# A change to a kernel

A Trainium2 kernel in raw Bass for eight cores. Each change is traced through the code before it is run; then its result is given, and at the end why.

## The inputs

From the reference program:

~~~python
kernel_name = 'mk_seq_postln_d1_jaxref_r8_698a29'
_drawn_inputs = setup_inputs
def setup_inputs(seed: int=0):
    np.random.seed(seed)
    _w = jnp.asarray
    def _L0_attn_setup():
        import jax, jax.numpy as jnp
        import numpy as np
        B, L = (4, 256)
        D_MODEL, D_INNER, D_STATE, DT_RANK, D_CONV = (128, 256, 16, 64, 4)
        key = jax.random.key(seed)
        ks = jax.random.split(key, 10)
        s = lambda k, shape, sc: jax.random.normal(k, shape, dtype=jnp.float32) * sc
        return {'x': s(ks[0], (B, L, D_MODEL), 1.0), 'W_in': s(ks[1], (2 * D_INNER, D_MODEL), D_MODEL ** (-0.5)), 'conv_w': s(ks[2], (D_INNER, D_CONV), D_CONV ** (-0.5)), 'conv_b': s(ks[3], (D_INNER,), 0.02), 'A_log': jnp.log(jnp.arange(1, D_STATE + 1, dtype=jnp.float32)), 'D': jnp.ones((D_INNER,), dtype=jnp.float32), 'W_x': s(ks[4], (DT_RANK + 2 * D_STATE, D_INNER), D_INNER ** (-0.5)), 'W_dt': s(ks[5], (D_INNER, DT_RANK), DT_RANK ** (-0.5)), 'b_dt': s(ks[6], (D_INNER,), 0.02) - 4.0, 'W_out': s(ks[7], (D_MODEL, D_INNER), D_INNER ** (-0.5))}
    _L0_attn_in = _L0_attn_setup()
    def _L0_ffn_setup():
        import jax, jax.numpy as jnp
        import numpy as np
        E = 8
        K = 2
        D = 128
        P = 512
        key = jax.random.key(seed)
        ks = jax.random.split(key, 8)
        s = lambda fan_in: 1.0 / np.sqrt(fan_in)
        x = jax.random.normal(ks[0], (2, 256, D), dtype=jnp.float32)
        W1 = jax.random.normal(ks[1], (E, D, P), dtype=jnp.float32) * s(D)
        b1 = jax.random.normal(ks[2], (E, P), dtype=jnp.float32) * 0.01
        W2 = jax.random.normal(ks[3], (E, P, D), dtype=jnp.float32) * s(P)
        b2 = jax.random.normal(ks[4], (E, D), dtype=jnp.float32) * 0.01
        Wr = jax.random.normal(ks[5], (D, E), dtype=jnp.float32) * s(D)
        br = jax.random.normal(ks[6], (E,), dtype=jnp.float32) * 0.01
        return {'x': x, 'W1': W1, 'b1': b1, 'W2': W2, 'b2': b2, 'Wr': Wr, 'br': br}
    _L0_ffn_in = _L0_ffn_setup()
    _d = {'L0_attn_x': _L0_attn_in['x'], 'L0_attn_W_in': _L0_attn_in['W_in'], 'L0_attn_conv_w': _L0_attn_in['conv_w'], 'L0_attn_conv_b': _L0_attn_in['conv_b'], 'L0_attn_A_log': _L0_attn_in['A_log'], 'L0_attn_D': _L0_attn_in['D'], 'L0_attn_W_x': _L0_attn_in['W_x'], 'L0_attn_W_dt': _L0_attn_in['W_dt'], 'L0_attn_b_dt': _L0_attn_in['b_dt'], 'L0_attn_W_out': _L0_attn_in['W_out'], 'L0_ffn_W1': _L0_ffn_in['W1'], 'L0_ffn_b1': _L0_ffn_in['b1'], 'L0_ffn_W2': _L0_ffn_in['W2'], 'L0_ffn_b2': _L0_ffn_in['b2'], 'L0_ffn_Wr': _L0_ffn_in['Wr'], 'L0_ffn_br': _L0_ffn_in['br']}
    _x0 = _d['L0_attn_x']
    _d['L0_attn_x'] = jax.random.normal(jax.random.fold_in(jax.random.key(seed), 1), (4, 1024, 128), dtype=_x0.dtype)
    del _x0
    return _d
def setup_inputs(seed=0):
    import zlib
    import numpy as np
    out = dict(_drawn_inputs(seed))
    spreads = {'L0_attn_D': (1.0, 0.2)}
    factors = {'L0_attn_b_dt': 64.0,
     'L0_ffn_b1': 8.0,
     'L0_ffn_b2': 8.0,
     'L0_attn_W_x': 8.0,
     'L0_attn_W_dt': 8.0,
     'L0_attn_A_log': 8.0}
    for name, (base, spread) in spreads.items():
        noise = np.random.default_rng([zlib.crc32(name.encode()), seed]).standard_normal(out[name].shape)
        drawn = base * np.exp(spread * noise) if base else spread * noise
        out[name] = jnp.asarray(drawn.astype(out[name].dtype))
    for name, factor in factors.items():
        out[name] = (out[name] * factor).astype(out[name].dtype)
    return out
~~~

## The kernel

This version passes the check below. Parts that the changes do not touch are left out, as marked.

~~~python
from contextlib import ExitStack
import numpy as np
import concourse.bass as bass
from concourse import mybir
F32 = mybir.dt.float32
F32R = mybir.dt.float32r
ALU = mybir.AluOpType
ACT = mybir.ActivationFunctionType
AX_X = mybir.AxisListType.X
CORES = 8
P = 128
EPS = 1e-5
def mamba_moe_half(nc, xt, w_in_in, mats_in, wdt_in, vec_in, b2_in, w1_in, w2_in, out):
    DM, HALF = xt.shape[1:]
    TOKENS = 2 * HALF
    DI = wdt_in.shape[1]
    DH = DI // P
    RK = wdt_in.shape[0] - 1
    NS = (P - RK) // 4
    NE, PF = 2 * w1_in.shape[0], w1_in.shape[3]
    NC = PF // P
    TILES = HALF // P
    CHUNKS = 2
    TC = HALF // CHUNKS
    NT = TC // P
# ... lines 26 to 30 left out
    for name, width in widths:
        at[name] = slice(col, col + width)
        col += width
    NV = col
    NP = NS // 2
    PAIRS = CHUNKS * NP
    EF_RING, ABAR_RING, RING = 5, 6, 2
    Q = P // 2
    DG = DI // Q
    PAIR = DG * TC
    EXPERTS_HELD = 4
    HIDDEN = EXPERTS_HELD * NC
    FFN_AHEAD = 3
# ... lines 44 to 51 left out
    def sem(name):
        return ctx.enter_context(nc.semaphore(name))
    with ctx:
        mats = sb("mats", [P, 2 * DH + 2, P])
        wx, wout, ident, later_t = mats[:, 0:DH], mats[:, DH:2 * DH], mats[:, 2 * DH], mats[:, 2 * DH + 1]
# ... lines 57 to 65 left out
        a_exp, a_neg = sb("a_exp", [P, NS + NP]), sb("a_neg", [P, NS + NP])
# ... lines 67 to 73 left out
        gate = sb("gate", [P, DH, HALF])
# ... lines 75 to 78 left out
        h = [sb(f"h{i}", [P, DG, TC]) for i in range(RING)]
        hc = [sb(f"hc{i}", [P, DG, TC]) for i in range(RING)]
        carry = [sb(f"carry{c}", [P, NP, DG]) for c in range(CHUNKS)]
        h0_rows = [sb(f"h0_rows{i}", [P, DI]) for i in range(2)]
        gated_y = sb("gated_y", [P, DH, TC])
        x1 = sb("x1", [P, TILES, DM])
        w2_lo_late = sb("w2_lo_late", [P, NE // 2, NC, DM], F32R)
        x1t_hi, x1t_lo = ([sb(f"{n}{c}", [P, TC], F32R) for c in range(CHUNKS)] for n in ("x1t_hi", "x1t_lo"))
# ... lines 87 to 94 left out
        route_rows, b2_rows = sb("route_rows", [NE, TC]), sb("b2_rows", [NE, DM])
        weight = sb("weight", [P, NE, TC])
        weighted = [sb(f"weighted{i}", [P, TC]) for i in range(2)]
        total = [sb(f"total{i}", [P, TC]) for i in range(2)]
        w2 = sb("w2", [P, NE, NC, DM], scope=before_ctx)
        hidden = sb("hidden", [P, HIDDEN, TC], scope=before_ctx)
# ... lines 101 to 105 left out
        hidden_lo_ring = sb("hidden_lo", [P, HIDDEN, TC], F32R)
# ... lines 107 to 114 left out
        h_flat, hc_flat = (ring[1][:].rearrange("p g t -> p (g t)") for ring in (h, hc))
# ... lines 116 to 119 left out
        abar_of = [by_group(abar[:, n % ABAR_RING]) for n in range(PAIRS - 1)] + [by_group(ef_room[-1][:])]
        dt_after = h[0][:].rearrange("p g t -> p (g t)")[:, 0:2 * DI].rearrange("p (c d) -> p c d", c=2)
        b_warm_rows = gated_y[RK:RK + NS].rearrange("p i t -> p (i t)")
# ... lines 123 to 127 left out
        hidden_hi = hidden_hi_room[:, 0:EXPERTS_HELD, 0:NC * TC].rearrange("p e (c t) -> p e c t", c=NC)
        hidden_lo = hidden_lo_ring[:].rearrange("p (e c) t -> p e c t", c=NC)
        AB, C = ps("AB", [P, 2048]), ps("C", [P, 1024])
        A, B = AB[:, 0:1024], AB[:, 1024:2048]
# ... lines 132 to 139 left out
        b_rows, c_rows, drive = banks[0][:, 0:TC], banks[0][:, TC:2 * TC], by_group(B)
        h0_turn_bank = [banks[i][:, DI:DI + DG] for i in (7, 1)]
        h0_rows_bank = [banks[i][:, 0:DI] for i in (7, 1)]
        ysum_bank = banks[6]
# ... lines 144 to 146 left out
        attn_bank = [(banks[7], banks[0])[c][:, 0:TC] for c in range(CHUNKS)]
        x1t_bank = [(banks[1], banks[0])[c][:, 0:TC] for c in range(CHUNKS)]
        score_bank = [(banks[7], banks[0])[c][:, TC:TC + NT * NE] for c in range(CHUNKS)]
        route_bank = [(banks[1], banks[0])[c][0:NE, 0:TC] for c in range(CHUNKS)]
        sum_bank = banks[0][:, 0:TC]
        bias_bank = banks[1][:, TC:2 * TC]
        route_dram = nc.dram_tensor("route_scratch", (NE, TC), F32, kind="Internal").ap()
        w_xr_loaded, w_z_loaded = sem("w_xr_loaded"), sem("w_z_loaded")
        xw_loaded, xm_loaded, vec_loaded = sem("xw_loaded"), sem("xm_loaded"), sem("vec_loaded")
        mats_loaded, wdt_loaded, w1_loaded = sem("mats_loaded"), sem("wdt_loaded"), [sem(f"w1_loaded{i}") for i in range(4)]
        w2_loaded, b2_loaded = sem("w2_loaded"), sem("b2_loaded")
        dt_crossed, u_crossed = ([sem(f"{n}_crossed{c}") for c in range(CHUNKS)] for n in ("dt", "u"))
        dt_own, u_own, dt_own_moved = sem("dt_own"), [sem(f"u_own{c}") for c in range(CHUNKS)], sem("dt_own_moved")
        warmup_set, dve_set, pool_set, wr_split, select_set, picks_set, d_diag_ready, h0_cleared = (
            sem("warmup_set"), sem("dve_set"), sem("pool_set"), sem("wr_split"), sem("select_set"), sem("picks_set"),
            sem("d_diag_ready"), sem("h0_cleared"))
        xr_ready, conv_begun, conv_step = sem("xr_ready"), sem("conv_begun"), sem("conv_step")
        tapped_ready, pool_conv_step, last_ready, last_tapped = (
            sem("tapped_ready"), sem("pool_conv_step"), sem("last_ready"), sem("last_tapped"))
        xs_ready, z_ready, gate_ready = sem("xs_ready"), sem("z_ready"), sem("gate_ready")
        xdbl_w_ready, b_warm_ready, warm_copied, b_rows_copied = (
            sem("xdbl_w_ready"), sem("b_warm_ready"), sem("warm_copied"), sem("b_rows_copied"))
        xdbl_m_ready, main_copied, bc_ready = sem("xdbl_m_ready"), sem("main_copied"), sem("bc_ready")
        v_w_ready, v_m_ready, xst_ready = sem("v_w_ready"), sem("v_m_ready"), sem("xst_ready")
        late_summed, bc_rounded = sem("late_summed"), sem("bc_rounded")
        dt_w_ready, dt_m_ready, u_w_ready = sem("dt_w_ready"), sem("dt_m_ready"), sem("u_w_ready")
        a_exp_ready, a_ready, later_ready = sem("a_exp_ready"), sem("a_ready"), sem("later_ready")
        e_ready, f_dve, f_pool, h0_turned = sem("e_ready"), sem("f_dve"), sem("f_pool"), sem("h0_turned")
# ... lines 175 to 180 stand in the diff
        ln1_step, ln1_pow, ln1_done = sem("ln1_step"), sem("ln1_pow"), sem("ln1_done")
        ln2_step, ln2_pow, ln2_done = sem("ln2_step"), sem("ln2_pow"), sem("ln2_done")
        x1t_ready, x1t_hi_done, x1t_lo_done = sem("x1t_ready"), sem("x1t_hi_done"), sem("x1t_lo_done")
        score_ready, router_step, router_exp, route_turned, route_copied = (
            sem("score_ready"), sem("router_step"), sem("router_exp"), sem("route_turned"), sem("route_copied"))
        route_stored = sem("route_stored")
        weight_loaded = [sem(f"weight_loaded{i}") for i in range(4)]
        w1_hi_done, w1_split = sem("w1_hi_done"), sem("w1_split")
        w2_hi_done, w2_split = [sem(f"w2_hi_done{k}") for k in range(NE // 2)], [sem(f"w2_split{k}") for k in range(NE // 2)]
        hidden_hi_act, hidden_hi_dve, hidden_split = sem("hidden_hi_act"), sem("hidden_hi_dve"), sem("hidden_split")
        w1_ready, gelu_done, y_ready, y_taken, ffn_added = (
            sem("w1_ready"), sem("gelu_done"), sem("y_ready"), sem("y_taken"), sem("ffn_added"))
        bias_ready, bias_taken, term_weighed = sem("bias_ready"), sem("bias_taken"), sem("term_weighed")
        sum_ready, out_stored = sem("sum_ready"), sem("out_stored")
        def half_of(ring, e, j):
            return ring[:, e % EXPERTS_HELD, j * NC // 2:(j + 1) * NC // 2]
        def late_half(e, j):
            return wide_late[(2 * e + j) % 4].rearrange("p (c t) -> p c t", c=NC // 2)
        def hidden_room_free(engine, e):
            engine.wait_ge(scan_done, PAIRS)
            engine.wait_ge(y_ready, NE + e - EXPERTS_HELD + 1)
        TERMS = NE + 1
        def tokens(c):
            return slice(c * TC, (c + 1) * TC)
        def tiles(c):
            return slice(c * NT, (c + 1) * NT)
        LATE, EARLY = slice(TILES // 2, TILES), slice(0, TILES // 2)
# ... lines 208 to 214 left out
        def half_of_channels(j):
            return slice(j * Q, (j + 1) * Q)
        def over_groups(rows):
            return rows.unsqueeze(1).to_broadcast([P, DG, TC])
        block = ctx.enter_context(nc.Block())
        @block.sync
        def _(sp):
# ... lines 222 to 228 left out
            def cross_dt(c):
                sp.wait_ge(dt_m_ready, c + 1)
                for j in range(2):
                    sp.dma_start(dt_both[half_of_channels(1 - j), j::2, tokens(c)],
                                 dt_m[half_of_channels(j), :, tokens(c)]).then_inc(dt_crossed[c], 16)
            def cross_u(c):
                for j in range(2):
                    sp.wait_ge(u_own[c], j + 1)
                    sp.dma_start(u_both[half_of_channels(1 - j), j::2, tokens(c)],
                                 u_both[half_of_channels(j), j::2, tokens(c)]).then_inc(u_crossed[c], 16)
# ... lines 239 to 241 left out
            for j in range(2):
                sp.dma_start(dt_both[half_of_channels(j), j::2, tokens(1)],
                             dt_m[half_of_channels(j), :, tokens(1)]).then_inc(dt_own_moved, 16)
# ... lines 245 to 248 left out
            sp.wait_ge(route_copied, CHUNKS)
# ... lines 250 to 255 left out
            sp.dma_start(out[0:TC].rearrange("(t p) c -> p t c", p=P), x1[:, tiles(0), :]).then_inc(out_stored, 16)
            sp.wait_ge(ln2_done, CHUNKS)
            sp.dma_start(out[(CHUNKS - 1) * TC:].rearrange("(t p) c -> p t c", p=P),
                         x1[:, tiles(CHUNKS - 1), :]).then_inc(out_stored, 16)
            sp.wait_ge(out_stored, 16 * CHUNKS)
        @block.gpsimd
        def _(pool):
# ... lines 263 to 268 left out
            def over_partitions(rows):
                return rows.unsqueeze(2).to_broadcast([P, 2 * NS, Q])
            def rest_of_w1(k):
                two = slice(2 * k, 2 * k + 2)
                pool.wait_ge(w1_hi_done, k + 1)
                pool.tensor_tensor(w1_lo[:, two], w1_raw[:, two], w1_hi[:, two].bitcast(F32), ALU.subtract).then_inc(w1_split, 1)
            def decay_rates():
                pool.wait_ge(vec_loaded, 16)
                pool.wait_ge(pool_set, 4)
                pool.tensor_tensor(a_exp[:], euler[:, 0:1].to_broadcast([P, NS + NP]), alog, ALU.pow).then_inc(a_exp_ready, 1)
                pool.wait_ge(a_exp_ready, 1)
                pool.tensor_scalar(a_neg[:], a_exp[:], -1.0, None, ALU.mult).then_inc(a_ready, 1)
            def conv_by_pool():
                i = channels_of(BY_POOL)
                pool.wait_ge(last_ready, 1)
                for back in range(1, TAPS):
                    pool.tensor_scalar(tapped[:, back - 1, 0:back], last_kept[:, TAPS - 1 - back:], conv_w[:, i, TAPS - 1 - back:TAPS - back],
                                       None, ALU.mult).then_inc(last_tapped, 1)
                pool.wait_ge(last_tapped, TAPS - 1)
                pool.wait_ge(conv_begun, BY_POOL + 1)
                for back in range(1, TAPS):
# ... lines 290 to 292 left out
                    pool.tensor_tensor(xs_m[:, i], xs_m[:, i], tapped[:, back - 1], ALU.add).then_inc(pool_conv_step, 1)
            def own_dt():
                pool.wait_ge(u_own[0], 2)
                for j in range(2):
                    p = half_of_channels(j)
                    pool.tensor_copy(dt_both[p, j::2, tokens(0)], dt_m[p, :, tokens(0)]).then_inc(dt_own, 1)
            def own_u():
                pool.wait_ge(dt_m_ready, 2)
                pool.wait_ge(xs_ready, 2 * DH)
                for j in range(2):
                    p = half_of_channels(j)
                    pool.tensor_tensor(u_both[p, j::2, tokens(1)], dt_m[p, :, tokens(1)], xs_m[p, :, tokens(1)],
                                       ALU.mult).then_inc(u_own[1], 1)
            def d_row(i):
                pool.tensor_scalar(d_diag[:, i, :], ident, d_skip[:, i:i + 1], None, ALU.mult).then_inc(d_diag_ready, 1)
# ... lines 308 to 310 left out
            pool.tensor_tensor(select[:], over_partitions(ident[:, RK:RK + 2 * NS]), over_partitions(ident[:, RK + 2 * NS:P]),
                               ALU.add).then_inc(select_set, 1)
# ... lines 313 to 319 left out
            for s in range(BY_DVE, NS):
                pool.wait_ge(e_ready, s + BY_DVE + 1)
                pool.tensor_tensor(ef[s % EF_RING][:], ef[s % EF_RING][:], u_w[:], ALU.mult).then_inc(f_pool, 1)
            def power(step, value, done, v, r):
                pool.wait_ge(step, value)
                pool.tensor_tensor(r[:], v[:], minus_half[:], ALU.pow).then_inc(done, 1)
            def route_exp(c):
                pool.wait_ge(router_step, ROUTER_STEPS * c + 3)
                pool.tensor_tensor(e_below[:], euler[:], below[:], ALU.pow).then_inc(router_exp, 1)
            def add_term(m):
                pool.wait_ge(term_weighed, m + 1)
                if m == 0:
                    pool.tensor_tensor(total[0][:], x1[:, tiles(0), :].rearrange("p t d -> p (t d)"), weighted[0][:],
                                       ALU.add).then_inc(ffn_added, 1)
# ... lines 334 to 343 stand in the diff
                if 2 * k < NE // 2:
                    pool.wait_ge(y_ready, 2 * k + 2)
                pool.tensor_tensor(w2_lo[k], w2[:, 2 * k:2 * k + 2], w2_hi[k].bitcast(F32), ALU.subtract).then_inc(w2_split[k], 1)
            LN = 2 * NT + 1
            rest_of_w1(0)
            rest_of_w1(1)
            rest_of_w1(2)
            rest_of_w1(3)
            power(ln1_step, LN, ln1_pow, vareps, rstd)
            rest_of_w2(2)
            route_exp(0)
            pool.wait_ge(router_step, ROUTER_STEPS)
            rest_of_w2(3)
            add_term(0)
            add_term(1)
            add_term(2)
            rest_of_w2(0)
            add_term(3)
            add_term(4)
            rest_of_w2(1)
            add_term(5)
            add_term(6)
            power(ln1_step, 2 * LN, ln1_pow, vareps, rstd)
# ... lines 367 to 376 stand in the diff
        def _(act):
            act.dma_start(vec[:], vec_in).then_inc(vec_loaded, 16)
            act.preload_act_table(ACT.Silu)
            def conv_begin(k):
                dst = xs_w if k < DH else xs_m[:]
                i = channels_of(k)
                act.wait_ge(xr_ready, k + 1)
                act.activation(dst[:, i, :], xr_bank[k], ACT.Identity, bias=conv_b[:, i:i + 1],
                               scale=conv_w[:, i, TAPS - 1:TAPS]).then_inc(conv_begun, 1)
            def silu_x(k):
# ... lines 387 to 401 left out
            def gate_z(i):
                act.wait_ge(z_ready, i + 1)
                act.activation(gate[:, i, :], z_bank[i], ACT.Silu).then_inc(gate_ready, 1)
# ... lines 405 to 423 left out
            for k, half in enumerate((LATE, EARLY)):
                act.wait_ge(v_w_ready, k + 1)
                act.activation(dt_w[:, half], vw_bank[:, half], ACT.Softplus).then_inc(dt_w_ready, 1)
            for c in range(CHUNKS):
                act.wait_ge(v_m_ready, c + 1)
                act.activation(dt_m[:, :, tokens(c)], vm_bank[c], ACT.Softplus).then_inc(dt_m_ready, 1)
# ... lines 430 to 434 left out
            def decay(n):
                c, k = divmod(n, NP)
                act.wait_ge(dt_crossed[c], 16 * 2)
                act.wait_ge(*((dt_own, 2) if c == 0 else (dt_own_moved, 16 * 2)))
                if n == PAIRS - 1:
# ... lines 440 to 442 left out
                act.activation(abar_of[n], dt_both[:, :, tokens(c)], ACT.Exp,
# ... lines 444 to 449 left out
            def carry_out(k):
                act.wait_ge(scan_done, k + 1)
                act.copy(carry[1][:, k, :], h[k % RING][:, :, TC - 1]).then_inc(carried, 1)
# ... lines 453 to 456 left out
            for s in range(BY_DVE):
                for k, half in enumerate((LATE, EARLY)):
# ... lines 459 to 464 left out
            for k in range(NP):
# ... lines 466 to 480 left out
            for n in range(NP + 1, PAIRS - 2):
                decay(n)
                if n == NP + 1:
                    carry_out(NP - 1)
            decay(PAIRS - 2)
            decay(PAIRS - 1)
# ... lines 487 to 490 left out
            def x1_hi(c):
                act.wait_ge(x1t_ready, c + 1)
                act.copy(x1t_hi[c][:], x1t_bank[c]).then_inc(x1t_hi_done, 1)
# ... lines 494 to 496 left out
            def weigh_term(m):
                if m == 1:
                    act.wait_ge(bias_ready, 1)
                    act.copy(weighted[1][:], bias_bank).then_inc(term_weighed, 1)
# ... lines 501 to 504 left out
                if m > 1:
                    act.wait_ge(ffn_added, m - 1)
                for t in range(NT):
                    w = slice(t * P, (t + 1) * P)
                    ins = act.activation(weighted[m % 2][:, w], y_of[e][:, w], ACT.Copy, scale=route[:, t, e:e + 1])
                ins.then_inc(term_weighed, 1)
            def gelus(c):
                for pair in range(NE * NC // 2):
# ... lines 513 to 522 left out
                    if E < EXPERTS_HELD:
                        act.wait_ge(w1_split, E + 1)
                    if c == 0 and E * NC >= HIDDEN:
                        act.wait_ge(y_ready, E - EXPERTS_HELD + 1)
                    for i in range(2):
                        before = wide[G % 2][:, i * TC:(i + 1) * TC] if c == 0 else late_half(e, j)[:, i]
# ... lines 529 to 545 left out
        def _(dve):
# ... lines 547 to 550 left out
            def conv_taps(k):
# ... lines 552 to 557 left out
                for back in range(1, TAPS):
# ... lines 559 to 561 left out
                    kept = slice(back, HALF) if k < DH else slice(0, HALF)
                    behind = xr_bank[k][:, 0:HALF - back] if k < DH else xr_back(i, back)
                    ins = dve.scalar_tensor_tensor(out=dst[:, i, kept], in0=behind, scalar=tap, in1=dst[:, i, kept],
                                                   op0=ALU.mult, op1=ALU.add)
# ... lines 566 to 573 left out
            dve.tensor_tensor(fold[:], ident[:, 0:Q], ident[:, Q:P], ALU.add).then_inc(picks_set, 1)
            dve.tensor_reduce(turn_pick[:], ident.rearrange("p (t r) -> p r t", t=TILES)[:, 0:2, :], AX_X, ALU.add).then_inc(picks_set, 1)
            def u_of_warm(k, half):
                dve.wait_ge(dt_w_ready, k + 1)
                dve.tensor_tensor(u_w[:, half], xst_bank[:, half], dt_w[:, half], ALU.mult).then_inc(u_w_ready, 1)
            lo = slice(RK + 2 * NS, P)
# ... lines 580 to 585 left out
            dve.tensor_tensor(dt_after[:, 1], dt_w[:, TILES - 2], dt_w[:, TILES - 1], ALU.add).then_inc(late_summed, 1)
# ... lines 587 to 595 left out
            dve.tensor_tensor(dt_after[:, 0], dt_after[:, 1], dt_w[:, 1], ALU.add).then_inc(late_summed, 1)
            dve.wait_ge(dt_m_ready, 1)
            dve.wait_ge(xs_ready, 2 * DH)
            for j in range(2):
                p = half_of_channels(j)
                dve.tensor_tensor(u_both[p, j::2, tokens(0)], dt_m[p, :, tokens(0)], xs_m[p, :, tokens(0)],
                                  ALU.mult).then_inc(u_own[0], 1)
# ... lines 603 to 609 left out
            for s in range(BY_DVE):
                for k, half in enumerate((LATE, EARLY)):
                    dve.wait_ge(e_ready, 2 * s + k + 1)
                    dve.tensor_tensor(ef[s][:, half], warm_decay[k], u_w[:, half], ALU.mult).then_inc(f_dve, 1)
            def drive_in(n):
                c = n // NP
# ... lines 616 to 619 left out
                dve.tensor_tensor(drive, u_both[:, :, tokens(c)], over_groups(b_rows), ALU.mult).then_inc(drive_done, 1)
            def scan(n):
                c, k = divmod(n, NP)
                dve.wait_ge(drive_done, n + 1)
                dve.wait_ge(abar_ready, n + 1)
                if n == 1:
                    dve.wait_ge(dt_crossed[1], 16 * 2)
                    dve.wait_ge(dt_own_moved, 16 * 2)
                    dve.wait_ge(u_own[1], 2)
                dve.wait_ge(*((carry_ready, k + 1) if c == 0 else (carried, k + 1)))
                if n >= RING:
# ... lines 631 to 636 stand in the diff
            def times_c(n):
                dve.wait_ge(scan_done, n + 1)
                dve.wait_ge(c_ready, n + 1)
# ... lines 640 to 653 stand in the diff
                    dve.bn_stats(st[:, i, :], bank[:, i * P:(i + 1) * P]).then_inc(step, 1)
                dve.wait_ge(step, first + NT)
                for i in range(NT):
                    dve.bn_aggr(mv[:, i, :], st[:, i, :]).then_inc(step, 1)
                dve.wait_ge(step, first + 2 * NT)
                dve.tensor_scalar(ve[:], mv[:, :, 1], EPS, None, ALU.add).then_inc(step, 1)
            def normalise(c, bank, powered, mv, r, done):
                dve.wait_ge(powered, c + 1)
                for i in range(NT):
                    ins = dve.tensor_scalar(x1[:, c * NT + i, :], bank[:, i * P:(i + 1) * P], mv[:, i, 0:1], r[:, i:i + 1],
                                            ALU.subtract, ALU.mult)
                ins.then_inc(done, 1)
            def x1_lo(c):
                dve.wait_ge(x1t_hi_done, c + 1)
                dve.tensor_tensor(x1t_lo[c][:], x1t_bank[c], x1t_hi[c][:].bitcast(F32), ALU.subtract).then_inc(x1t_lo_done, 1)
            def over_experts(column):
                return column.unsqueeze(2).to_broadcast([P, NT, NE])
            def router(c):
# ... lines 672 to 674 left out
                dve.tensor_tensor(score[:], score_bank[c].rearrange("p (t e) -> p t e", t=NT),
                                  br.unsqueeze(1).to_broadcast([P, NT, NE]), ALU.add).then_inc(router_step, 1)
# ... lines 677 to 689 left out
                dve.tensor_tensor_scan(rank[:].rearrange("p t e -> p (t e)"), not_first[:].rearrange("p t e -> p (t e)"),
                                       equal[:].rearrange("p t e -> p (t e)"), 0.0, ALU.mult,
                                       ALU.add).then_inc(router_step, 1)
                dve.tensor_reduce(n_above[:], above[:], AX_X, ALU.add).then_inc(router_step, 1)
                step(8)
                dve.tensor_scalar(room[:], n_above[:], -1.0, 2.0, ALU.mult, ALU.add).then_inc(router_step, 1)
# ... lines 696 to 698 left out
                dve.tensor_tensor(rank[:], rank[:], equal[:], ALU.mult).then_inc(router_step, 1)
                step(11)
                dve.tensor_tensor(chosen[:], rank[:], above[:], ALU.add).then_inc(router_step, 1)
# ... lines 702 to 704 left out
                dve.tensor_tensor(emask[:], escore[:], chosen[:], ALU.mult).then_inc(router_step, 1)
                step(14)
                dve.tensor_reduce(esum[:], emask[:], AX_X, ALU.add).then_inc(router_step, 1)
                step(15)
                dve.reciprocal(einv[:], esum[:]).then_inc(router_step, 1)
                step(16)
                if c > 0:
                    dve.wait_ge(route_turned, c)
                    dve.wait_ge(term_weighed, TERMS)
                dve.tensor_tensor(route[:], emask[:], over_experts(einv[:]), ALU.mult).then_inc(router_step, 1)
            def weigh(e):
# ... lines 716 to 722 stand in the diff
                hidden_room_free(dve, e)
                dve.wait_ge(hidden_hi_act, e + 1)
                dve.tensor_tensor(half_of(hidden_lo, e, 0), late_half(e, 0), half_of(hidden_hi, e, 0).bitcast(F32),
                                  ALU.subtract).then_inc(hidden_split, 1)
                dve.wait_ge(gelu_done, (NE + e) * NC // 2 + 2)
                dve.tensor_copy(half_of(hidden_hi, e, 1), late_half(e, 1)).then_inc(hidden_hi_dve, 1)
                dve.wait_ge(hidden_hi_dve, e + 1)
                dve.tensor_tensor(half_of(hidden_lo, e, 1), late_half(e, 1), half_of(hidden_hi, e, 1).bitcast(F32),
                                  ALU.subtract).then_inc(hidden_split, 1)
            normed2 = (total[0][:], sum_bank)
            def norm2_begin(c):
                dve.wait_ge(*((ffn_added, TERMS), (sum_ready, 1))[c])
                statistics(c, normed2[c], stats2, meanvar2, vareps2, ln2_step)
            def norm2_end(c):
                normalise(c, normed2[c], ln2_pow, meanvar2, rstd2, ln2_done)
            def norm1_begin(c):
                dve.wait_ge(attn_ready, c + 1)
                statistics(c, attn_bank[c], stats, meanvar, vareps, ln1_step)
            def norm1_end(c):
                normalise(c, attn_bank[c], ln1_pow, meanvar, rstd, ln1_done)
            for n in range(NP):
                drive_in(n)
# ... lines 745 to 751 stand in the diff
            norm1_end(0)
            drive_in(9)
            x1_lo(0)
            scan(9)
            times_c(9)
            router(0)
            drive_in(10)
            scan(10)
            times_c(10)
            for n in range(11, PAIRS):
                drive_in(n)
                scan(n)
                times_c(n)
            gate_y(1)
            norm1_begin(1)
# ... lines 767 to 778 stand in the diff
                    norm2_end(0)
            norm2_begin(1)
            norm2_end(1)
        @block.tensor
        def _(pe):
            pe.wait_ge(warmup_set, 1)
            for _ in range(3):
                pe.matmul(banks[7], warmup[:, 0:P], warmup[:, 0:512], start=True, stop=True)
            pe.wait_ge(w_xr_loaded, 16)
            pe.wait_ge(xw_loaded, 16)
            for k in range(2 * DH):
# ... lines 790 to 812 left out
            for t in range(TILES):
                for i in range(DH):
                    ins = pe.transpose(xst_bank[:, t, i * P:(i + 1) * P], xs_w[:, i, t * P:(t + 1) * P], ident)
# ... lines 816 to 828 left out
            for t in range(TILES):
                ins = pe.matmul(bw_bank[:, t, :], b_warm_rows[:, t * P:(t + 1) * P], ident[RK:RK + NS, RK:RK + NS], start=True, stop=True)
# ... lines 831 to 833 left out
            for c in range(CHUNKS):
                for i in range(DH):
                    ins = pe.matmul(vm_bank[c][:, i, :], wdt[:, i * P:(i + 1) * P], dt_rank_m[:, tokens(c)], start=True, stop=True)
# ... lines 837 to 840 left out
            pe.wait_ge(dt_w_ready, 2)
            pe.matmul(later_bank[:, EARLY, :], later_t, dt_w[:, EARLY, :], start=True, stop=False)
            pe.wait_ge(late_summed, 2)
            pe.matmul(later_bank[:, EARLY, :], ones[:], dt_after, start=False, stop=True).then_inc(later_ready, 1)
            def skip_in(c):
                if c == 0:
                    pe.wait_ge(bc_ready, 1)
                    pe.wait_ge(d_diag_ready, DH)
                else:
                    pe.wait_ge(gated, c)
                for i in range(DH):
# ... lines 852 to 860 stand in the diff
            def spread(bank, row, n, ready):
                c = n // NP
                pe.matmul(bank, select[RK:P, row:row + 2].rearrange("p r q -> p (r q)"),
                          bc_parts[RK:P, tokens(c)], start=True, stop=True).then_inc(ready, 1)
            def rows_of_b(n):
                if n == 0:
                    pe.wait_ge(select_set, 1)
                    pe.wait_ge(u_w_ready, 2)
                else:
                    pe.wait_ge(drive_done, n)
                spread(b_rows, 2 * (n % NP), n, b_ready)
            def rows_of_c(n):
                pe.wait_ge(drive_done, n + 1)
                if n > 0:
                    pe.wait_ge(hc_done, n)
                spread(c_rows, NS + 2 * (n % NP), n, c_ready)
            def rows_for(n):
                rows_of_c(n)
                if n + 1 < PAIRS:
# ... lines 880 to 891 left out
                                    ef[s % EF_RING][:, t, :], start=(j == 0), stop=(j == 1))
                ins.then_inc(ef_read, 1)
            def turn_states(k):
                if k == 0:
                    pe.wait_ge(picks_set, 2)
                pe.wait_ge(h0_copied, k + 1)
                for g in range(DG):
                    for j in range(2):
                        ins = pe.matmul(h0_turn_bank[k % 2][j * Q:(j + 1) * Q, g:g + 1], h0_rows[k % 2][:, g * Q:(g + 1) * Q],
                                        turn_pick[:, j:j + 1], start=True, stop=True)
# ... lines 902 to 917 stand in the diff
            def x1_turn(c):
                pe.wait_ge(ln1_done, c + 1)
                for t in range(NT):
                    ins = pe.transpose(x1t_bank[c][:, t * P:(t + 1) * P], x1[:, c * NT + t, :], ident)
                ins.then_inc(x1t_ready, 1)
            def split_product(bank, lhs_hi, lhs_lo, rhs_hi, rhs_lo, first=True, last=True, rhs_lo_ready=None):
                pe.matmul(bank, lhs_lo, rhs_hi, start=first, stop=False)
                pe.matmul(bank, lhs_hi, rhs_hi, start=False, stop=False)
                if rhs_lo_ready is not None:
                    pe.wait_ge(*rhs_lo_ready)
                return pe.matmul(bank, lhs_hi, rhs_lo, start=False, stop=last)
            def scores(c):
                pe.wait_ge(x1t_lo_done, c + 1)
                if c == 0:
                    pe.wait_ge(wr_split, 2)
                for t in range(NT):
                    w = slice(t * P, (t + 1) * P)
                    ins = split_product(score_bank[c][:, t * NE:(t + 1) * NE], x1t_hi[c][:, w], x1t_lo[c][:, w], wr_hi[:], wr_lo[:])
                ins.then_inc(score_ready, 1)
            def first_layer(c, e):
                for k in range(0, NC, 2):
                    G = (NE * NC * c + NC * e + k) // 2
                    if c == 0 and e % 2 == 0 and k == 0:
                        pe.wait_ge(w1_split, e // 2 + 1)
                    if e + k == 0:
                        pe.wait_ge(x1t_hi_done, c + 1)
                    if G == 0:
                        pe.wait_ge(e_ready, NS + BY_DVE)
                    half = 2 * e + k // 2
                    if c > 0 and half >= 4:
                        pe.wait_ge(hidden_split, half - 3)
                    elif G >= 2 and (c == 0 or half < 2):
                        pe.wait_ge(gelu_done, G - 1)
                    bank = wide[G % 2] if c == 0 else wide_late[half % 4]
                    for j in range(2):
                        w = slice((k + j) * P, (k + j + 1) * P)
                        ins = split_product(bank[:, j * TC:(j + 1) * TC], w1_hi[:, e, w], w1_lo[:, e, w], x1t_hi[c][:],
                                            x1t_lo[c][:], rhs_lo_ready=(x1t_lo_done, c + 1) if e + k + j == 0 else None)
                    ins.then_inc(w1_ready, 1)
            def second_layer(c, e):
                E = NE * c + e
                if E == 0:
                    pe.wait_ge(w2_loaded, 16)
                    pe.wait_ge(router_step, 1)
                if E == 1:
                    pe.wait_ge(term_weighed, 2)
                if E >= 2:
                    pe.wait_ge(*((term_weighed, E) if E < NE + 2 else (y_taken, E - 1 - NE)))
                if c > 0:
                    pe.wait_ge(w2_split[e // 2], 1)
                    for k in range(NC):
                        if k % 2 == 0:
                            pe.wait_ge(hidden_split, 2 * e + k // 2 + 1)
                        i, hi, lo = e % (EXPERTS_HELD), w2_hi[e // 2][:, e % 2, k, :], w2_lo[e // 2][:, e % 2, k, :]
                        ins = split_product(y_of[E][:, 0:TC], hi, lo, hidden_hi[:, i, k], hidden_lo[:, i, k], k == 0, k == NC - 1)
                    ins.then_inc(y_ready, 1)
                    return
                for k in range(NC):
                    if k % 2 == 0:
                        pe.wait_ge(gelu_done, (NC * E + k) // 2 + 1)
                    for t in range(NT):
                        w = slice(t * P, (t + 1) * P)
                        ins = pe.matmul(y_of[E][:, w], hidden[:, (NC * E + k) % HIDDEN, w], w2[:, e, k, :],
                                        start=(k + t == 0), stop=(k == NC - 1 and t == NT - 1))
                ins.then_inc(y_ready, 1)
            def bias_term():
                pe.wait_ge(b2_loaded, 16)
                pe.wait_ge(route_copied, 1)
                for t in range(NT):
                    w = slice(t * P, (t + 1) * P)
                    ins = pe.matmul(bias_bank[:, w], route_rows[:, w], b2_rows[:], start=(t == 0), stop=(t == NT - 1))
                ins.then_inc(bias_ready, 1)
            def route_turn(c):
                pe.wait_ge(router_step, ROUTER_STEPS * (c + 1))
                for t in range(NT):
# ... lines 993 to 1009 stand in the diff
                    ins = pe.matmul(sum_bank[:, w], weighted[(NE - 1) % 2][:, w], ident, start=False, stop=(t == NT - 1))
                ins.then_inc(sum_ready, 1)
            skip_in(0)
            rows_of_b(0)
            start_state(0)
            start_state(1)
            turn_states(0)
            rows_for(0)
            start_state(2)
            start_state(3)
            for k in range(NP - 1):
# ... lines 1021 to 1023 left out
                if k > 0:
                    sum_pair(k - 1)
                if k + 2 < NP:
# ... lines 1027 to 1029 left out
            sum_pair(NP - 2)
            rows_for(NP - 1)
            residual(0)
            sum_pair(NP - 1)
# ... lines 1034 to 1036 left out
            sum_pair(8)
# ... lines 1038 to 1040 left out
            first_layer(0, 0)
            first_layer(0, 1)
            sum_pair(9)
            route_turn(0)
            first_layer(0, 2)
            rows_for(10)
            second_layer(0, 0)
            bias_term()
            sum_pair(10)
            rows_for(11)
            for k in range(1, 5):
                second_layer(0, k)
                first_layer(0, k + 2)
                sum_pair(10 + k)
                rows_for(11 + k)
            second_layer(0, 5)
            first_layer(0, 7)
            residual(1)
            sum_pair(15)
            out_projection(1)
            second_layer(0, 6)
            x1_turn(1)
            second_layer(0, 7)
            scores(1)
            first_layer(1, 0)
            for e in range(1, FFN_AHEAD):
# ... lines 1067 to 1076 stand in the diff
    batches, length, width = x.shape
    half = length // 2
    per_batch = CORES // batches
    w_x = np.asarray(inputs["L0_attn_W_x"])
    w_dt = np.asarray(inputs["L0_attn_W_dt"])
    inner, rank = w_dt.shape
    halves = lambda v: np.asarray(v).reshape(inner // P, P).T
    every = lambda v: np.broadcast_to(np.asarray(v), (P, len(v)))
    conv_w = np.asarray(inputs["L0_attn_conv_w"])
    b1 = np.asarray(inputs["L0_ffn_b1"])
    vec = np.concatenate([
# ... lines 1088 to 1095 left out
        np.eye(P, dtype=np.float32)[:, None], np.tri(P, k=-1, dtype=np.float32)[:, None]], axis=1)
# ... lines 1097 to 1108 left out
    for core in range(CORES):
# ... lines 1110 to 1126 left out
~~~

## The check

Each version is built for the chip and then run in the instruction-level simulator with its race detector on. The run must end, and the outputs must be finite and agree with the reference within bounds. A version can fail by a data race, a semaphore race, a deadlock, NaN or inf, wrong values, a read of memory that it has not written, or a refusal by the build. The simulator fills memory that was never written with NaN and refuses most reads of bytes that still belong to an earlier tile.

## Change 1, to the kernel above

~~~diff
--- before.py
+++ after.py
@@ -175,6 +175,7 @@
         carry_ready, carried = sem("carry_ready"), sem("carried")
         abar_ready, b_ready, c_ready = sem("abar_ready"), sem("b_ready"), sem("c_ready")
         drive_done, scan_done, hc_done, hc_summed = sem("drive_done"), sem("scan_done"), sem("hc_done"), sem("hc_summed")
+        hc_half, gated_half = sem("hc_half"), sem("gated_half")
         h0_copied, b_warm_cleared = sem("h0_copied"), sem("b_warm_cleared")
         ef_read = sem("ef_read")
         gated, attn_ready = sem("gated"), sem("attn_ready")
@@ -334,10 +335,16 @@
                     return
                 pool.wait_ge(ffn_added, m)
                 pool.tensor_tensor(total[0][:], total[0][:], weighted[m % 2][:], ALU.add).then_inc(ffn_added, 1)
+            def add_x1():
+                pool.wait_ge(y_taken, 1)
+                pool.wait_ge(x1t_lo_done, CHUNKS)
+                for k, part in enumerate((x1t_hi, x1t_lo)):
+                    if k > 0:
+                        pool.wait_ge(ffn_added, TERMS + k)
+                    pool.tensor_tensor(total[1][:], total[1][:], part[1][:].bitcast(F32), ALU.add).then_inc(ffn_added, 1)
             def add_expert(e):
                 pool.wait_ge(y_taken, e + 1)
-                if e > 1:
-                    pool.wait_ge(ffn_added, TERMS + e - 1)
+                pool.wait_ge(ffn_added, TERMS + e + 1)
                 pool.tensor_tensor(total[1][:], total[1][:], weighted[e % 2][:], ALU.add).then_inc(ffn_added, 1)
             def rest_of_w2(k):
                 pool.wait_ge(w2_hi_done[k], 1)
@@ -367,10 +374,11 @@
             add_term(7)
             route_exp(1)
             add_term(8)
+            add_x1()
             add_expert(1)
             add_expert(2)
             power(ln2_step, LN, ln2_pow, vareps2, rstd2)
-            for e in range(3, NE - 2):
+            for e in range(3, NE - 1):
                 add_expert(e)
             power(ln2_step, 2 * LN, ln2_pow, vareps2, rstd2)
         @block.scalar
@@ -631,6 +639,8 @@
                     dve.wait_ge(hc_done, n - RING + 1)
                     dve.wait_ge(carried, min(n - RING + 1, NP))
                 for g in range(DG):
+                    if n == NP and g == 2:
+                        gate_y(0)
                     ins = dve.tensor_tensor_scan(h[n % RING][:, g], abar_of[n][:, g], drive[:, g],
                                                  carry[c][:, k, g:g + 1], ALU.mult, ALU.add)
                 ins.then_inc(scan_done, 1)
@@ -640,14 +650,21 @@
                 dve.wait_ge(b_ready, min(n + 2, PAIRS))
                 if n >= RING:
                     dve.wait_ge(hc_summed, n - RING + 1)
+                if n == PAIRS - 1:
+                    for i in range(DH):
+                        two = slice(2 * i, 2 * i + 2)
+                        rows = c_rows.unsqueeze(1).to_broadcast([P, 2, TC])
+                        dve.tensor_tensor(hc[n % RING][:, two], h[n % RING][:, two], rows, ALU.mult).then_inc(*((hc_done, 1) if i else (hc_half, 1)))
+                    return
                 dve.tensor_tensor(hc[n % RING][:], h[n % RING][:], over_groups(c_rows), ALU.mult).then_inc(hc_done, 1)
             def gate_y(c):
                 dve.wait_ge(hc_summed, NP * (c + 1))
                 dve.wait_ge(gate_ready, DH)
                 if c > 0:
                     dve.wait_ge(attn_ready, c)
-                dve.tensor_tensor(gated_y[:], ysum_bank.rearrange("p (h t) -> p h t", h=DH), gate[:, :, tokens(c)],
-                                  ALU.mult).then_inc(gated, 1)
+                for i in range(DH):
+                    dve.tensor_tensor(gated_y[:, i], ysum_bank[:, i * TC:(i + 1) * TC], gate[:, i, tokens(c)],
+                                      ALU.mult).then_inc(*((gated, 1) if i else (gated_half, 1)))
             def statistics(c, bank, st, mv, ve, step):
                 first = (2 * NT + 1) * c
                 for i in range(NT):
@@ -716,7 +733,7 @@
                 dve.wait_ge(y_ready, NE + e + 1)
                 dve.wait_ge(weight_loaded[e // 2], 16)
                 if e > 0:
-                    dve.wait_ge(ffn_added, TERMS + max(e - 2, 0))
+                    dve.wait_ge(ffn_added, TERMS + (e if e > 2 else 0))
                 dve.scalar_tensor_tensor(out=(weighted[e % 2] if e else total[1])[:], in0=y_of[NE + e][:, 0:TC],
                                          scalar=b2[:, e:e + 1], in1=weight[:, e, :], op0=ALU.add, op1=ALU.mult).then_inc(y_taken, 1)
             def split_hidden(e):
@@ -745,7 +762,6 @@
                 scan(n)
                 times_c(n)
             drive_in(8)
-            gate_y(0)
             scan(8)
             norm1_begin(0)
             times_c(8)
@@ -767,12 +783,12 @@
             norm1_end(1)
             x1_lo(1)
             router(1)
-            for e in range(FFN_AHEAD):
+            for e in range(EXPERTS_HELD):
                 split_hidden(e)
             for e in range(NE):
                 weigh(e)
-                if e + FFN_AHEAD < NE:
-                    split_hidden(e + FFN_AHEAD)
+                if e + EXPERTS_HELD < NE:
+                    split_hidden(e + EXPERTS_HELD)
                 if e == 1:
                     norm2_begin(0)
                 if e == 2:
@@ -852,9 +868,11 @@
                     pe.matmul(ysum_bank[:, i * TC:(i + 1) * TC], d_diag[:, i, :], xs_m[:, i, tokens(c)], start=(i == 0),
                               stop=False)
             def sum_pair(n):
-                pe.wait_ge(hc_done, n + 1)
+                pe.wait_ge(*((hc_half, 1) if n == PAIRS - 1 else (hc_done, n + 1)))
                 for g in range(DG):
                     i, q = divmod(g, 2)
+                    if n == PAIRS - 1 and g == 2:
+                        pe.wait_ge(hc_done, n + 1)
                     ins = pe.matmul(ysum_bank[q * Q:(q + 1) * Q, i * TC:(i + 1) * TC], fold[:], hc[n % RING][:, g, :],
                                     start=False, stop=(n % NP == NP - 1 and i == DH - 1))
                 ins.then_inc(hc_summed, 1)
@@ -902,16 +920,16 @@
                 ins.then_inc(h0_turned, 1)
             def residual(c):
                 if c > 0:
-                    pe.wait_ge(hc_done, PAIRS)
+                    pe.wait_ge(hc_half, 1)
                 else:
                     pe.wait_ge(carry_ready, NP)
                 for t in range(NT):
                     first = HALF + c * TC + t * P
                     pe.matmul(attn_bank[c][:, t * P:(t + 1) * P], x_sb[:, first:first + P], ident, start=(t == 0), stop=False)
             def out_projection(c):
-                pe.wait_ge(gated, c + 1)
-                for t in range(NT):
-                    for i in range(DH):
+                for i in range(DH):
+                    pe.wait_ge(*((gated, c + 1) if i else (gated_half, c + 1)))
+                    for t in range(NT):
                         ins = pe.matmul(attn_bank[c][:, t * P:(t + 1) * P], gated_y[:, i, t * P:(t + 1) * P], wout[:, i, :],
                                         start=False, stop=(t == NT - 1 and i == DH - 1))
                 ins.then_inc(attn_ready, 1)
@@ -993,17 +1011,10 @@
                     ins = pe.transpose(route_bank[c][:, t * P:(t + 1) * P], route[:, t, :], ident)
                 ins.then_inc(route_turned, 1)
             def sum_turn():
+                pe.wait_ge(ffn_added, TERMS + NE)
                 for t in range(NT):
                     w = slice(t * P, (t + 1) * P)
-                    pe.matmul(sum_bank[:, w], ident, x1[:, NT + t, :], start=(t == 0), stop=False)
-                pe.wait_ge(y_taken, NE - 1)
-                for t in range(NT):
-                    w = slice(t * P, (t + 1) * P)
-                    pe.matmul(sum_bank[:, w], weighted[(NE - 2) % 2][:, w], ident, start=False, stop=False)
-                pe.wait_ge(ffn_added, TERMS + NE - 3)
-                for t in range(NT):
-                    w = slice(t * P, (t + 1) * P)
-                    pe.matmul(sum_bank[:, w], total[1][:, w], ident, start=False, stop=False)
+                    pe.matmul(sum_bank[:, w], total[1][:, w], ident, start=(t == 0), stop=False)
                 pe.wait_ge(y_taken, NE)
                 for t in range(NT):
                     w = slice(t * P, (t + 1) * P)
@@ -1067,10 +1078,14 @@
                 first_layer(1, e)
                 if e == ROUTE_AFTER[1]:
                     route_turn(1)
-            for e in range(NE):
+            second_layer(1, 0)
+            first_layer(1, FFN_AHEAD)
+            for e in range(1, NE):
                 second_layer(1, e)
-                if e + FFN_AHEAD < NE:
-                    first_layer(1, e + FFN_AHEAD)
+                if e == 1:
+                    first_layer(1, FFN_AHEAD + 1)
+                if e + FFN_AHEAD + 1 < NE:
+                    first_layer(1, e + FFN_AHEAD + 1)
             sum_turn()
 def layout(inputs):
     x = np.asarray(inputs["L0_attn_x"])
~~~

### Trace

1. The hunks in order.
   - New semaphores `hc_half` and `gated_half`.
   - Pool: `add_x1` adds `x1t_hi[1]` and `x1t_lo[1]` into `total[1]`. `add_expert` always waits `TERMS + e + 1`, and its loop now runs to e=6.
   - `scan(8)` calls `gate_y(0)` before group 2, and the call after `drive_in(8)` goes.
   - `times_c(15)` is split in two, signalling `hc_half` then `hc_done`.
   - `gate_y` is split in two, signalling `gated_half` then `gated`.
   - `weigh` has a new `ffn_added` threshold.
   - DVE splits four experts ahead instead of three.
   - PE: `sum_pair(15)` starts on `hc_half`, `residual(1)` waits `hc_half` instead of `hc_done` 16, and `out_projection` loops by channel half.
   - `sum_turn` drops the x1 and `weighted[0]` matmuls. The chunk-1 layer order changes.

2. Sizes: length 1024, HALF=512, TC=256, NT=2, DI=256, DH=2, Q=64, DG=4. NS=(128-64)/4=16, NP=8, PAIRS=16, NE=8, TERMS=9, NC=4.

3. `ffn_added` counts. Terms 0..8 bring it to 9. `add_x1` brings 10 and 11, its second add waiting `TERMS + 1` = 10, which is the first add. `add_expert(1)` waits 11 and makes 12; e=2 waits 12 and makes 13; e=6 waits 16 and makes 17. `sum_turn` waits `TERMS + NE` = 17. The counts agree.

4. Can `weigh(e)` overwrite `weighted[e % 2]` too early? `weigh(3)` waits 12, which is `add_expert(1)`. `weigh(7)` waits 16, which is `add_expert(5)`. `weigh(1)` and `weigh(2)` wait 9, all terms added. Each matches the previous reader of that slot.

5. Who writes what `add_x1` reads? `total[1]` comes from `weigh(0)`, covered by `y_taken` 1. `x1t_lo[1]` is covered by `x1t_lo_done` 2, and DVE had waited `x1t_hi_done` 2 before that, so `x1t_hi[1]` is covered too. All are SBUF operands of shape [128,256], legal for Pool. Layout: `y_of` in chunk 1 is channel by token, as is x1t, and `sum_turn` transposes `total[1]` with `ident`, so x1 returns token-major. Hi plus lo recovers x1 up to a small rounding.

6. Could the first `add_x1` increment be mixed up with `add_term(8)`? Both come from the Pool queue, which the Trainium skill describes as FIFO per core, with an instruction completing only when all eight cores are done. Core k starts its next share only after finishing its current one, so the join of the earlier instruction comes first, and count 9 remains `add_term(8)`.

7. `sum_turn` begins in bank 0 with `start=(t == 0)` after `ffn_added` 17. That chain passes through `weigh(0)`, which waits `weight_loaded[0]`, whose load follows the `route_copied` wait on SP. Earlier readers of the bank are therefore behind it. Terms summed: total with x1 and experts 0..6, then `weighted[1]` for expert 7 after `y_taken` 8. None is lost or doubled.

8. Does the chunk-1 order deadlock? PE runs second 0, first 3, second 1, first 4, first 5, second 2, first 6, second 3, first 7, then seconds 4..7.
   - DVE `split_hidden(3)` needs `y_ready` 8, all of chunk 0, and first 3, which comes after second 0; second 0 needs `hidden_split` 2 only.
   - First 5 has halves 10 and 11 and waits `hidden_split` 7 and 8, which is split 3, done before `weigh(0)`.
   - Second 2 waits `y_taken` 1, and `weigh(0)` needs `y_ready` 9 from second 0.
   - Split 5 needs `y_ready` 10, from second 1.
   - First 6 waits `hidden_split` 10, split 4. First 7 waits 12, split 5. Split 7 needs `y_ready` 12, from second 3.
   - `norm2_end(0)` needs the Pool power after `add_expert(2)`, fed by `weigh(2)` before it.
   
   No cycle appears in the printed lines.

9. `gate_y(0)` inside `scan(8)`: it waits `hc_summed` 8, from `sum_pair(7)`, whose `hc_done` 8 came from `times_c(7)`. The waits of `scan(8)` now come before it: `abar_ready` 9, `carried` 7, `drive_done` 9, `hc_done` 7. Their printed producers are scans and Act decays, not `gated`; some Act lines are left out. `scan_done` still rides on the last group's scan.

10. `gate_y` halves: `out_projection(0)` writes bank 7 and `out_projection(1)` bank 0 while DVE may still read `ysum_bank`, which is `banks[6]`. These banks differ. `skip_in(1)` waits `gated` 1, the second half, and DVE is in order, so bank 6 is free. `out_projection` reads `gated_y[:, i]` only after that half's signal. The reordered loop leaves one `start` in `residual` and the `stop` on the last matmul.

11. `times_c(15)`: i=0 covers groups 0:2 and increments `hc_half`; i=1 covers 2:4 and increments `hc_done` to 16. `sum_pair(15)` reads groups 0 and 1 after `hc_half` and waits `hc_done` 16 at g=2. It writes bank 6, which DVE does not touch then. The data of hc is ordered.

12. `residual(1)` is the other user of `hc_half`. Which memory did its old wait protect? It writes `attn_bank[1]`, defined as `banks[0][:, 0:TC]`. The operand of both halves of `times_c(15)` is `c_rows`, defined as `banks[0][:, TC:2 * TC]`. Same 2 KiB bank, columns 0:256 against 256:512, all partitions.
    - DVE sequence: the i=0 multiply completes, `hc_half` becomes 1, then i=1 reads `c_rows` for 2×256 elements and completes `hc_done` 16.
    - PE sequence: `first_layer(0, 7)`, then `pe.wait_ge(hc_half, 1)`, then matmuls into bank 0 columns 0:256. The `hc_done` 16 wait comes only later, inside `sum_pair(15)` at g=2.

13. Does another wait close that gap? Before `residual(1)` PE has `second_layer(0, 5)`, with waits on gelus and terms, and `first_layer(0, 7)` with G=14 and 15, waiting `gelu_done` 13 and 14. `rows_for(15)` waits `hc_done` 15 at most. None of these is incremented by, or behind, the second half of `times_c(15)`. The first x_sb matmul and the second DVE multiply are unordered.

14. Do disjoint columns excuse it? The Trainium skill's PSUM page says that a TensorE write and a VectorE access to one bank and quadrant collide even at different addresses, with wrong reads and an error. The kernel itself guards this bank as a whole: `times_c` waits `b_ready` n+2, so that the next `b_rows` write into bank 0 is over before `c_rows` is read. The old `hc_done` 16 gave `residual(1)` the same protection, and the new wait removes half of it.

15. Weighing: the counters, the chunk-1 reordering and the x1 path hold. The one fault found is in step 12: PE writes bank 0 while DVE's second `times_c(15)` half may still read it. On a schedule where PE already stands at that wait, they overlap directly. The forecast is a report of a PSUM bank conflict at `residual(1)`, ahead of any wrong value.

Verdict before the run: it fails with a data race (chance of passing: 10 in 100).

### Result

The version failed with a data race.

~~~text
PsumBankConflict: PSUM bank conflict (core 0): PE WRITE(AB) and the earlier DVE READ(AB) both use PSUM bank 0, partitions 0-31, and nothing orders them: the earlier instruction is DVE instruction #159 and engine PE is only synchronized with DVE instructions through #158.
Prior Instruction I-1067 : DVE TensorTensor out=[dt.float32@hc1_set+512:[[1024, 128], [1, 512]]] in=[dt.float32@h1_set+512:[[1024, 128], [1, 512]], dt.float32@AB_set+256:[[2048, 128], [0, 2], [1, 256]]] op=AluOpType.mult  update:S[hc_done]++1
Current Instruction I-1882 :  PE Matmult wait:S[hc_half]>=1 out=[dt.float32@AB_set:[[2048, 128], [1, 128]]] in=[dt.float32@mats_set+512:[[768, 128], [1, 128]], dt.float32@x_sb_set+768:[[1024, 128], [1, 128]]] start_tensor_calc=True stop_tensor_calc=False tile_size=(128, 128) tile_position=(0, 0) 
~~~

## Trying a fix

Step 12 found this fault: DVE instruction #159, the `hc1_set+512` multiply updating `hc_done`, reads bank 0, while the Matmult waiting `S[hc_half]>=1` writes it from `residual(1)`. A repair can put that write behind `hc_done` 16; moving `sum_pair(15)` first retains its early start on `hc_half`.

~~~diff
--- before.py
+++ after.py
@@ -921,5 +921,5 @@
             def residual(c):
                 if c > 0:
-                    pe.wait_ge(hc_half, 1)
+                    pe.wait_ge(hc_done, PAIRS)
                 else:
                     pe.wait_ge(carry_ready, NP)
@@ -1067,6 +1067,6 @@
             second_layer(0, 5)
             first_layer(0, 7)
+            sum_pair(15)
             residual(1)
-            sum_pair(15)
             out_projection(1)
             second_layer(0, 6)
~~~

`residual(1)` again waits for both `c_rows` reads. `sum_pair(15)` uses bank 6 and `hc`, and does not need the residual, so the swap adds no cycle; the residual's `start` still precedes `out_projection(1)`. The counts of `hc_half`, `hc_done` and `hc_summed` stay the same. The stopped run may hide a later fault in the `ffn_added` counts, the rounding of x1 or the chunk-1 order, though steps 3 to 8 recount well. A pass is likely. Chance of passing: 84 in 100.

The patched version passed the check.

The run confirms that the reported conflict is gone and that the check finds no second fault behind it; the patched version was not run on a chip. The patch cures the fault and keeps the early first half of `sum_pair(15)`. It gives up only starting the residual on `hc_half`. The move alone would order the pair, since `sum_pair(15)` waits for `hc_done` 16 before its last matmuls; neither edit was run alone. The printed lines show no other place to mend.

## Why change 1 failed

The deciding rule is the Trainium skill's PSUM page: a TensorE write and a VectorE read of one bank and quadrant must not overlap, whatever the columns. Hardware does not stall: it raises an error and the read mostly returns wrong data, so a chip would be harmed whenever the two overlap (not run). Before the change, `residual(1)` waited for the whole of `times_c(15)`, one instruction then.

The trace in hindsight. Steps 12 to 14 decided it. Step 8 is false in "second 0 needs `hidden_split` 2 only": `second_layer(1, 0)` has E=8, so it also waits `term_weighed` 8 and `w2_split[0]`. Its conclusion of no printed cycle is consistent with the pass, since the patched version keeps that layer order. Step 7's claim that the weight load follows the `route_copied` wait rests on left-out SP lines, and step 9 leans on left-out Act lines. Step 9 also misnames the producers: `drive_done` 9 comes from `drive_in(8)`, `hc_done` 7 from `times_c(6)` and `carried` 7 from Act's `carry_out`; none of these waits for `gated` in the printed lines, so its conclusion stands. The patched version keeps the Pool sums, the split gating and the `scan(8)` placement, so the simulator met no fault there.

To carry over. When an instruction is split and a consumer's wait moves to the first part's signal, check every PSUM bank that the later part still accesses, not just the data that the consumer reads. A TensorE write to other columns of that bank, in a quadrant that the later part accesses, still needs the last part's completion.
